# Macaron block: expert FFN, causal line-feature attention, expert FFN

A Trainium2 kernel in raw Bass, and a series of changes to it. Each change is traced through the code, then its result is given.

The residual `core.x` stays in SBUF while an expert FFN, an attention stage and a second expert FFN update it, and every engine runs its own program ordered by counting semaphores. In `lines`, eight blocks of 512 rows are normalised, turned, projected and made into fp16 query and key line features, which go to DRAM with the values. In `attend`, each of eight groups runs 40 units: the tensor engine writes score halves into three two-bank slots, the scalar engine exponentiates them into a ring of four `probs` slots, gpsimd masks the diagonal units, and the tensor engine sums the weighted values in `out_bank`. The vector engine copies each finished chunk out, divides it by its row sum and writes it to one half of `heads`. The tensor engine projects that into `proj_bank`, and the vector engine adds pairs of row tiles to `x`.

## The inputs

The reference program's inputs, by name, type and shape:

~~~text
L0_attn_x: float32 [2, 2048, 256]
L0_attn_W1_q: float32 [512, 64]
L0_attn_W2_q: float32 [512, 64]
L0_attn_W1_k: float32 [256, 64]
L0_attn_W2_k: float32 [256, 64]
L0_attn_W_v: float32 [256, 256]
L0_attn_b_v: float32 [256]
L0_attn_W_o: float32 [256, 256]
L0_attn_b_o: float32 [256]
L0_ffn_gate_w: float32 [16, 256]
L0_ffn_gate_b: float32 [16]
L0_ffn_We1: float32 [16, 256, 128]
L0_ffn_be1: float32 [16, 128]
L0_ffn_We2: float32 [16, 128, 256]
L0_ffn_be2: float32 [16, 256]
L0_ffn_We3: float32 [16, 256, 128]
L0_ffn_be3: float32 [16, 128]
L0_ffn_ws1: float32 [256, 256]
L0_ffn_bs1: float32 [256]
L0_ffn_ws2: float32 [256, 256]
L0_ffn_bs2: float32 [256]
L0_ffn_ws3: float32 [256, 256]
L0_ffn_bs3: float32 [256]
~~~

## The kernel

This version passes the check below. Parts that the changes do not touch are left out, as marked.

~~~python
from collections import namedtuple
from contextlib import ExitStack
import concourse.bass as bass
from concourse import mybir
FP32 = mybir.dt.float32
FP16 = mybir.dt.float16
BF16 = mybir.dt.bfloat16
I32 = mybir.dt.int32
ALU = mybir.AluOpType
ACT = mybir.ActivationFunctionType
AX = mybir.AxisListType.X
P = 128
BATCH, T, D = 2, 2048, 256
DC = D // P
TILES = BATCH * T // P
BT = 4
BLOCKS = TILES // BT
BW = BT * P
EPS = 1e-5
E, G, TOPK, INTER = 16, 4, 2, 128
SHARED = 2 * INTER
ROUND = 4
SLOT_TILES = -(-((TOPK * TILES * P + E * (P - 1)) // P) // ROUND) * ROUND
TO_WHOLE = 1.5 * 2.0 ** 23
LOWEST = -3.0e38
H, PL = 16, 6
DH = D // H
HG = 4
GROUPS = H // HG
HR = P // HG
QW = 512
QC = T // QW
KT = T // P
SCALE = 6.0 ** -0.5
def dma_rows(ap):
    return ap.rearrange("(n p) d -> p n d", p=P)
# ... lines 37 to 41 left out
def setup(nc, core, x_dram, ctx):
    sb = lambda name, shape, dt=FP32: ctx.enter_context(nc.sbuf_tensor(name, shape, dt))
# ... lines 44 to 55 left out
    core.banks = ctx.enter_context(nc.psum_tensor("banks", [P, 8, 512], FP32))
    core.bank = [core.banks[:, i, :] for i in range(8)]
    x_loaded = ring_semaphores(nc, "x_loaded", BLOCKS)
    with nc.Block() as block:
        filled = nc.alloc_semaphore(name="filled")
        @block.sync
        def _(sp):
            rows = dma_rows(x_dram.rearrange("b t d -> (b t) d"))
            for b in range(BLOCKS):
                sp.dma_start(core.x[:, b * BT:(b + 1) * BT, :], rows[:, b * BT:(b + 1) * BT, :]).then_inc(x_loaded[b], 16)
        @block.gpsimd
        def _(pool):
            pool.memset(core.ident[:], 0.0)
            pool.memset(core.ident16[:], 0.0)
            pool.memset(core.before[:], 1.0)
            pool.memset(core.ones[:], 1.0)
            pool.memset(core.lower4[:], 1.0).then_inc(filled, 1)
            pool.iota(core.falling[:], [[-1, E]], base=E, channel_multiplier=0, allow_small_or_imprecise_dtypes=True)
            pool.iota(core.full_tiles[:], [[P, TILES]], base=0, channel_multiplier=0, allow_small_or_imprecise_dtypes=True)
            pool.iota(core.row_id[:], [[1, P]], base=0, channel_multiplier=0, allow_small_or_imprecise_dtypes=True)
            pool.iota(core.part_id[:], [[0, 1]], base=0, channel_multiplier=1, allow_small_or_imprecise_dtypes=True)
            pool.iota(core.tile_of_pair[:], [[1, TILES], [0, TOPK]], base=0, channel_multiplier=0, allow_small_or_imprecise_dtypes=True)
            pool.iota(core.tile_id[:], [[1, SLOT_TILES]], base=0, channel_multiplier=0, allow_small_or_imprecise_dtypes=True)
            pool.wait_ge(filled, 1)
            for eye in (core.ident, core.ident16):
                pool.affine_select(out=eye[:], in_=eye[:], compare_op=ALU.not_equal, fill=1.0, base=0,
                                   pattern=[[-1, P]], channel_multiplier=1)
            pool.affine_select(out=core.before[:], in_=core.before[:], compare_op=ALU.is_gt, fill=0.0, base=0,
                               pattern=[[1, P]], channel_multiplier=-1)
            pool.affine_select(out=core.lower4[:], in_=core.lower4[:], compare_op=ALU.is_gt, fill=0.0, base=0,
                               pattern=[[1, G], [-1, G]], channel_multiplier=0)
# ... lines 87 to 90 left out
        def step(ins):
            n[0] += 1
            ins.then_inc(sem.stat_step, 1)
            dve.wait_ge(sem.stat_step, n[0])
# ... lines 95 to 120 left out
def semaphores(nc, tag, names):
    names = names.split()
    return namedtuple("Semaphores", names)(*[nc.alloc_semaphore(name=f"{tag}_{name}") for name in names])
def ring_semaphores(nc, name, n):
    return [nc.alloc_semaphore(name=f"{name}{k}") for k in range(n)]
def give_back(nc, *kinds):
    nc.clear_and_free_semaphores([one for kind in kinds for one in kind])
    nc.all_engine_barrier()
# ... lines 129 to 136 left out
def has_block(n, lag):
    return not isinstance(n, int) or 0 <= n - lag < BLOCKS
def after(n, first):
    return not isinstance(n, int) or n >= first
def ffn(nc, core, w, xn_rows, y_slots, tag, x_loaded=None, out=None):
    ctx = ExitStack()
    with ctx:
        sb = lambda name, shape, dt=FP32: ctx.enter_context(nc.sbuf_tensor(f"{tag}_{name}", shape, dt))
# ... lines 145 to 149 left out
        UP = DC * 2 * INTER + 2
# ... lines 151 to 157 left out
        PAIRS = TILES * TOPK
# ... lines 159 to 201 left out
        def tile(buf, t):
            return buf[:, bass.ds(t, 1), :].rearrange("p o d -> p (o d)")
# ... lines 204 to 215 left out
        def _(sp):
            sp.dma_start(gate_rows, w["gate_w"]).then_inc(sem.gate_loaded, 16)
            for n, name in enumerate(("bs1", "bs3")):
                sp.dma_start(bs_rows[2 * n:2 * n + 2, :], w[name].rearrange("(c p) -> c p", p=P)).then_inc(sem.gate_loaded, 16)
            for n, name in enumerate(("be1", "be3")):
                sp.dma_start(be_rows[n * E:(n + 1) * E, :], w[name]).then_inc(sem.gate_loaded, 16)
            sp.dma_start(gate_b[:], over_partitions(w["gate_b"], P, E)).then_inc(sem.gate_loaded, 16)
            sp.dma_start(bs2[:], over_partitions(w["bs2"], P, D)).then_inc(sem.gate_loaded, 16)
            sp.dma_start(ws13[:, :, 0:SHARED], w["ws1"].rearrange("(c p) f -> p c f", p=P)).then_inc(sem.shared_loaded, 16)
            sp.dma_start(ws13[:, :, SHARED:], w["ws3"].rearrange("(c p) f -> p c f", p=P)).then_inc(sem.shared_loaded, 16)
            sp.dma_start(ws2[:], w["ws2"].rearrange("(c p) d -> p c d", p=P)).then_inc(sem.shared_loaded, 16)
            def store_block(n, q, r):
                sp.wait_ge(sem.staged, n + 1)
                sp.dma_start(dma_rows(xn_rows)[:, bass.ds(n * BT, BT), :], stage[:, q, :, :]).then_inc(stage_stored[q], 16)
            block_steps(sp, store_block, 0)
            for c in range(DC):
                sp.dma_start(w_all[:, :, 2 * c * INTER:(2 * c + 1) * INTER], w["We1"][:, c * P:(c + 1) * P, :].rearrange("e p i -> p e i")
                             ).then_inc(sem.experts_loaded, 16)
                sp.dma_start(w_all[:, :, (2 * c + 1) * INTER:(2 * c + 2) * INTER], w["We3"][:, c * P:(c + 1) * P, :].rearrange("e p i -> p e i")
                             ).then_inc(sem.experts_loaded, 16)
            sp.dma_start(w_all[:, :, UP:UP + D], w["We2"].rearrange("e i d -> i e d")).then_inc(sem.experts_loaded, 16)
            sp.dma_start(w_all[:, :, UP + D:], over_partitions(w["be2"], P, E, D)).then_inc(sem.experts_loaded, 16)
            def store_rows(n, j, r):
                sp.wait_ge(sem.y_ready, n + 1)
                sp.dma_start(y_slots[bass.ds(n * P, P), :], y_rows[:, j, :]).then_inc(row_stored[j], 16)
            expert_steps(sp, store_rows, 0)
            for stored in row_stored:
                sp.wait_ge(stored, 16 * (SLOT_TILES // ROUND))
            if out is not None:
                rows = dma_rows(out.rearrange("b t d -> (b t) d"))
                for g in range(TILES // 8):
                    sp.wait_ge(sem.combined, 8 * (g + 1))
                    sp.dma_start(rows[:, g * 8:(g + 1) * 8, :], x[:, g * 8:(g + 1) * 8, :]).then_inc(sem.out_stored, 16)
                sp.wait_ge(sem.out_stored, 16 * (TILES // 8))
        TO_COUNTS, TO_TOKENS = 2, 3
        @block.tensor
        def _(pe):
# ... lines 253 to 258 left out
            def gate_step(n, q, r):
                if has_block(n, 0):
# ... lines 261 to 264 left out
                    for c in range(DC):
                        for j in range(BT):
                            last = pe.transpose(bank[c][:, j * P:(j + 1) * P], stage[:, q, j, c * P:(c + 1) * P], core.ident[:])
                    last.then_inc(sem.turned, 1)
                if has_block(n, 1):
                    pe.wait_ge(sem.xnt0_ready, n)
# ... lines 271 to 273 left out
                    for c in range(DC):
                        last = pe.matmul(bank[2][0:E, :], gate_t[:, c, :], xnt[:, c, bass.ds((n - 1) * BW, BW)],
                                         start=(c == 0), stop=(c == DC - 1))
                    last.then_inc(sem.logits_ready, 1)
                if has_block(n, 2):
                    pe.wait_ge(sem.logits_kept, n - 1)
                    if after(n, 3):
                        pe.wait_ge(sem.logits_stored, n - 2)
                    for j in range(BT):
                        last = pe.matmul(bank[3][:, j * E:(j + 1) * E], logits_t[:, j * P:(j + 1) * P], core.ident[0:E, 0:E], start=True, stop=True)
                    last.then_inc(sem.logits_turned, 1)
            block_steps(pe, gate_step, 2)
            def shared_down(i):
                pe.wait_ge(sem.prod_ready, i + 1)
                for j in range(BT):
# ... lines 289 to 293 left out
                    if j % 2:
                        last.then_inc(sem.down_ready, 1)
            def shared_up(i):
                for f in range(4):
# ... lines 298 to 302 left out
                    for c in range(DC):
                        last = pe.matmul(bank[f][:, :], ws13[:, c, f * P:(f + 1) * P], xnt[:, c, bass.ds(i * BW, BW)],
                                         start=(c == 0), stop=(c == DC - 1))
                    last.then_inc(sem.up_ready, 1)
            def shared_pairs(first, end):
                with pe.Fori(first, end) as k:
                    for q in range(2):
                        shared_up(k * 2 + q)
                        shared_down(k * 2 + q - 1)
            pe.wait_ge(sem.shared_loaded, 48)
            pe.wait_ge(sem.logits_stored, BLOCKS)
            shared_up(0)
            shared_up(1)
            shared_down(0)
            shared_pairs(1, TO_COUNTS)
            pe.wait_ge(sem.pairs_ready, 1)
            pe.matmul(bank[6][:, :], core.before[:], assigned[:], start=True, stop=True)
            pe.matmul(bank[7][:, :], core.ones[:], assigned[:], start=True, stop=True).then_inc(sem.counted, 1)
            shared_pairs(TO_COUNTS, TO_TOKENS)
            pe.wait_ge(sem.hot_ready, 1)
            for q in range(PAIRS):
                last = pe.matmul(bank[7][:, 0:2 * SLOT_TILES], row_hot[:, q, :], tile_hot[:, q, :, :].rearrange("p a s -> p (a s)"),
                                 start=(q == 0), stop=(q == PAIRS - 1))
            last.then_inc(sem.inverted, 1)
            shared_pairs(TO_TOKENS, BLOCKS // 2)
            shared_down(BLOCKS - 1)
            pe.wait_ge(sem.lin_ready, 2 * BLOCKS)
            pe.wait_ge(sem.z_ready, 2 * BLOCKS)
            def emit(n, j, r):
                if runs(n, 0):
                    pe.wait_ge(row_loaded[j], 16 * r + 16)
                    if after(n, 2):
                        pe.wait_ge(sem.rows_kept, n - 1)
                    for c in range(DC):
                        last = pe.transpose(bank[j % 2][:, c * P:(c + 1) * P], rows_in[:, j, c * P:(c + 1) * P], core.ident[:])
                    last.then_inc(sem.rows_turned, 1)
                if runs(n, 1):
                    at, m = (j - 1) % ROUND, (j - 1) % 2
# ... lines 341 to 344 left out
                    for f in range(2):
                        for c in range(DC):
                            col_at = (2 * c + f) * INTER
                            last = pe.matmul(bank[2 + m][:, f * P:(f + 1) * P], w_up[:, at, col_at:col_at + INTER],
                                             rows_t[:, m, c * P:(c + 1) * P], start=(c == 0), stop=(c == DC - 1))
                    last.then_inc(sem.up_done, 1)
                if runs(n, 2):
                    at, m = (j - 2) % ROUND, (j - 2) % 2
                    pe.wait_ge(sem.down_kept, n - 1)
                    pe.wait_ge(sem.prod_done, n - 1)
                    if after(n, 4):
                        pe.wait_ge(sem.y_ready, n - 3)
                    pe.matmul(bank[4 + m][:, 0:D], prod_t[:, m, :], w_down[:, at, 0:D], start=True, stop=True).then_inc(sem.y_done, 1)
            expert_steps(pe, emit, 2)
        @block.scalar
        def _(act):
# ... lines 361 to 365 left out
            def gate_step(n, q, r):
                if has_block(n, 0):
                    act.wait_ge(sem.turned, n + 1)
                    act.activation(xnt[:, 0, bass.ds(n * BW, BW)], bank[0][:, :], ACT.Copy).then_inc(sem.xnt0_ready, 1)
                if has_block(n, 1):
                    act.wait_ge(sem.logits_ready, n)
# ... lines 372 to 402 left out
            def emit(n, j, r):
# ... lines 404 to 413 left out
                if runs(n, 1):
# ... lines 415 to 417 left out
                    if after(n, 3):
                        act.wait_ge(sem.prod_done, n - 2)
                    act.activation(gated[:, m, :], bank[2 + m][:, 0:P], ACT.Silu, bias=w_up[:, at, UP - 2:UP - 1]).then_inc(sem.gated_ready, 1)
            expert_steps(act, emit, 1)
        @block.gpsimd
        def _(pool):
# ... lines 424 to 438 left out
            def shared_out(i):
                for j in range(2):
                    pool.wait_ge(sem.z_ready, 2 * i + j + 1)
                    pair = x[:, bass.ds(i * BT + 2 * j, 2), :].rearrange("p n d -> p (n d)")
                    pool.tensor_tensor(pair, pair, z_half[:, j, :], ALU.add).then_inc(sem.z_added, 1)
            pool.wait_ge(sem.bs2_added, BLOCKS)
            for stored in stage_stored:
# ... lines 446 to 470 left out
        def _(dve):
            norm_statistics(nc, dve, None, core, s, sem, x_loaded)
            logits = table[0].rearrange("p (t e) -> p t e", e=E)
            def gate_step(n, q, r):
                if has_block(n, 0):
# ... lines 476 to 478 left out
                    for j in range(BT):
                        t = n * BT + j
                        last = dve.tensor_scalar(stage[:, q, j, :], tile(x, t), s.mean[:, bass.ds(t, 1)], s.rstd[:, bass.ds(t, 1)],
                                                 ALU.subtract, ALU.mult)
                    last.then_inc(sem.staged, 1)
                if has_block(n, 1):
                    dve.wait_ge(sem.turned, n)
                    dve.tensor_copy(xnt[:, 1, bass.ds((n - 1) * BW, BW)], bank[1][:, :]).then_inc(sem.xnt1_ready, 1)
                if has_block(n, 3):
                    dve.wait_ge(sem.logits_turned, n - 2)
# ... lines 489 to 494 left out
            def step(ins):
                n[0] += 1
                ins.then_inc(sem.route_step, 1)
                dve.wait_ge(sem.route_step, n[0])
# ... lines 499 to 625 left out
def attention(nc, core, w, tag):
    q_dram = nc.dram_tensor(f"{tag}_q", (BLOCKS, GROUPS, P, BW), FP16, kind="Internal").ap()
    k_dram = nc.dram_tensor(f"{tag}_k", (BLOCKS, GROUPS, P, BW), FP16, kind="Internal").ap()
    v_dram = nc.dram_tensor(f"{tag}_v", (BLOCKS, GROUPS, BT, P, P), FP32, kind="Internal").ap()
    lines(nc, core, w, f"{tag}_lines", q_dram, k_dram, v_dram)
    attend(nc, core, w, f"{tag}_attend", q_dram, k_dram, v_dram)
def lines(nc, core, w, tag, q_dram, k_dram, v_dram):
    ctx = ExitStack()
    with ctx:
        sb = lambda name, shape, dt=FP32: ctx.enter_context(nc.sbuf_tensor(f"{tag}_{name}", shape, dt))
# ... lines 636 to 657 left out
        WEIGHTS = 16 * 10
        @block.sync
        def _(sp):
            heads = [(w["W1_q"], 0), (w["W2_q"], 64), (w["W1_k"], 128), (w["W2_k"], 192), (w["W_v"], 256)]
            for weight, at in heads:
                n = weight.shape[1]
                sp.dma_start(w_now[:, :, at:at + n], weight[0:D, :].rearrange("(c p) n -> p c n", p=P)).then_inc(sem.weights_loaded, 16)
            for weight, at in heads[0:2]:
                sp.dma_start(w_prev[:, :, at:at + 64], weight[D:2 * D, :].rearrange("(c p) n -> p c n", p=P)).then_inc(sem.weights_loaded, 16)
            sp.dma_start(w_o[:], w["W_o"].rearrange("(c p) n -> p c n", p=P)).then_inc(sem.weights_loaded, 16)
            sp.dma_start(b_v[:], w["b_v"].rearrange("(c p) -> p c", p=P), allow_slow_non_contiguous=True).then_inc(sem.weights_loaded, 16)
            sp.dma_start(b_o[:], over_partitions(w["b_o"], P, D)).then_inc(sem.weights_loaded, 16)
            def step(n, q, r):
                if has_block(n, 2):
                    sp.wait_ge(sem.q_ready, 2 * (n - 1))
                    sp.sem_inc(sem.store_turn, 1)
                    sp.dma_start(q_dram[bass.ds(n - 2, 1), :, :, :].rearrange("o g p n -> p (o g) n"), q_out[:]).then_inc(sem.q_stored, 16)
                    sp.wait_ge(sem.k_ready, 2 * (n - 1))
                    sp.sem_inc(sem.store_turn, 1)
                    sp.dma_start(k_dram[bass.ds(n - 2, 1), :, :, :].rearrange("o g p n -> p (o g) n"), k_out[:]).then_inc(sem.k_stored, 16)
                if has_block(n, 0):
                    sp.wait_ge(sem.value_ready, BT * n + BT)
                    for j in range(BT):
                        sp.dma_start(v_dram[bass.ds(n, 1), :, j, :, :].rearrange("o g p n -> p (o g) n"),
                                     v_out[:, q, j, :, :].rearrange("p (g h) r -> p g (h r)", g=GROUPS)).then_inc(v_stored[q], 16)
            block_steps(sp, step, 2)
            for stored in v_stored:
                sp.wait_ge(stored, 16 * BT * BLOCKS // 2)
            sp.wait_ge(sem.q_stored, 16 * BLOCKS)
            sp.wait_ge(sem.k_stored, 16 * BLOCKS)
        @block.gpsimd
        def _(pool):
            pool.memset(feats[:], 0.0)
            pool.memset(xt[:], 0.0)
            pool.memset(v_out[:], 1.0)
            pool.memset(goes_on[:], 1.0).then_inc(sem.filled, 1)
            pool.wait_ge(sem.filled, 1)
            pool.memset(goes_on[:, 0:BLOCKS:BLOCKS // BATCH], 0.0).then_inc(sem.filled, 1)
            pool.wait_ge(sem.b_ready, 1)
            def step(n, q, r):
                if has_block(n, 0):
                    pool.wait_ge(sem.staged, n + 1)
                    part = x[:, bass.ds(n * BT, BT), :]
                    pool.tensor_tensor(part, part, b_o[:].rearrange("p (o d) -> p o d", o=1).to_broadcast([P, BT, D]), ALU.add
                                       ).then_inc(sem.bo_added, 1)
                if has_block(n, 1):
                    pool.wait_ge(sem.points_ready, BT * n)
                    if after(n, 2):
                        pool.wait_ge(sem.squared, n - 1)
                    p1, p2 = points[:, 1 - q, :, 0, :, :], points[:, 1 - q, :, 1, :, :]
                    o = other[:].rearrange("p (a h) c -> p a h c", h=H)
                    spread = lambda ap, m: ap.to_broadcast([P, 2 * BT, H, m])
                    pool.tensor_tensor(o[:, :, :, 0:3], p1[:, :, :, 1:4], spread(p2[:, :, :, 0:1], 3), ALU.mult)
                    pool.tensor_tensor(o[:, :, :, 3:5], p1[:, :, :, 2:4], spread(p2[:, :, :, 1:2], 2), ALU.mult)
                    pool.tensor_tensor(o[:, :, :, 5:6], p1[:, :, :, 3:4], p2[:, :, :, 2:3], ALU.mult).then_inc(sem.other_ready, 1)
            block_steps(pool, step, 1)
        @block.tensor
        def _(pe):
            pe.wait_ge(sem.weights_loaded, WEIGHTS)
            pe.wait_ge(sem.b_wide, 1)
            for c in range(DC):
                last = pe.matmul(bank[2][:, 0:D], b_v_wide[:, c, :], w_o[:, c, :], start=(c == 0), stop=(c == DC - 1))
            last.then_inc(sem.b_projected, 1)
            pe.wait_ge(sem.filled, 2)
            pe.wait_ge(sem.b_ready, 1)
            def step(n, q, r):
                if has_block(n, 0):
# ... lines 725 to 727 left out
                    for c in range(DC):
                        for j in range(BT):
                            last = pe.transpose(bank[c][:, j * P:(j + 1) * P], stage[:, q, j, c * P:(c + 1) * P], core.ident[:])
                    last.then_inc(sem.turned, 1)
                if has_block(n, 2):
                    pe.wait_ge(sem.feats_ready, n - 1)
                    for side, first, signal in ((0, 6, sem.q_turned), (1, 4, sem.k_turned)):
                        if side == 0 and after(n, 3):
                            pe.wait_ge(sem.q_ready, 2 * (n - 2))
                        if side == 1:
                            pe.wait_ge(sem.value_ready, BT * (min(n, BLOCKS) if isinstance(n, int) else n))
                            if after(n, 3):
                                pe.wait_ge(sem.k_ready, 2 * (n - 2))
                        for g in range(GROUPS):
# ... lines 742 to 747 left out
                            if g % 2:
                                last.then_inc(signal, 1)
                if has_block(n, 0):
                    pe.wait_ge(sem.xt_ready, 2 * n + 2)
                    for j in range(BT):
# ... lines 753 to 758 left out
                        for c in range(DC):
                            pe.matmul(bank[2 + j][:, 0:P], xt[:, c, j * P:(j + 1) * P], w_prev[:, c, :], start=False, stop=False)
                        pe.matmul(bank[2 + j], now(1), w_now[:, 1, :], start=False, stop=True).then_inc(sem.projected, 1)
            block_steps(pe, step, 2)
        @block.scalar
        def _(act):
            norm_statistics(nc, None, act, core, s, sem)
            act.wait_ge(sem.filled, 2)
            def step(n, q, r):
                if has_block(n, 0):
                    act.wait_ge(sem.turned, n + 1)
                    act.activation(xt[:, :, 0:1], xt[:, :, BW:BW + 1], ACT.Copy, scale=goes_on[:, bass.ds(n, 1)]).then_inc(sem.edge_ready, 1)
                    act.wait_ge(sem.edge_ready, n + 1)
                    for c in range(DC):
                        act.activation(xt[:, c, 1:], bank[c], ACT.Copy).then_inc(sem.xt_ready, 1)
                if has_block(n, 2):
                    for buf, first, turned, stored, signal in ((q_out, 6, sem.q_turned, sem.q_stored, sem.q_ready),
                                                               (k_out, 4, sem.k_turned, sem.k_stored, sem.k_ready)):
                        if after(n, 3):
                            act.wait_ge(stored, 16 * (n - 2))
                        for g in range(2):
                            act.wait_ge(turned, 2 * (n - 2) + g + 1)
                            act.activation(buf[:, 2 * g:2 * g + 2, :].rearrange("p g n -> p (g n)"), bank[first + g].bitcast(FP16), ACT.Copy
                                           ).then_inc(signal, 1)
                if has_block(n, 1):
                    act.wait_ge(sem.squared, n)
                    act.activation(size[:], size[:], ACT.Sqrt).then_inc(sem.size_ready, 1)
                if has_block(n, 0):
                    if after(n, 2):
                        act.wait_ge(sem.other_ready, n - 1)
                        act.wait_ge(sem.squared, n - 1)
                        act.wait_ge(v_stored[q], 16 * BT * r)
                    for j in range(BT):
                        act.wait_ge(sem.projected, BT * n + j + 1)
                        act.activation(points[:, q, j:2 * BT:BT, :, :, :].rearrange("p a b h c -> p a (b h c)"),
                                       bank[2 + j][:, 0:2 * P].rearrange("p (a n) -> p a n", a=2), ACT.Copy).then_inc(sem.points_ready, 1)
                        act.activation(v_out[:, q, j, :, 0:DH], bank[2 + j][:, 2 * P:].rearrange("p (h d) -> p h d", h=H), ACT.Copy
                                       ).then_inc(sem.value_ready, 1)
            block_steps(act, step, 2)
        STEPS = 9
        @block.vector
        def _(dve):
            dve.wait_ge(sem.weights_loaded, WEIGHTS)
            dve.tensor_copy(b_v_wide[:], b_v[:].rearrange("p (c o) -> p c o", o=1).to_broadcast([P, DC, P])).then_inc(sem.b_wide, 1)
            norm_statistics(nc, dve, None, core, s, sem)
            dve.wait_ge(sem.b_projected, 1)
            dve.tensor_tensor(b_o[:], bank[2][:, 0:D], b_o[:], ALU.add).then_inc(sem.b_ready, 1)
            dve.wait_ge(sem.filled, 2)
            def step_block(n, q, r):
                if has_block(n, 0):
                    if after(n, 2):
                        dve.wait_ge(sem.turned, n - 1)
                    for j in range(BT):
                        t = n * BT + j
                        last = dve.tensor_scalar(stage[:, q, j, :], x[:, bass.ds(t, 1), :].rearrange("p o d -> p (o d)"),
                                                 s.mean[:, bass.ds(t, 1)], s.rstd[:, bass.ds(t, 1)], ALU.subtract, ALU.mult)
                    last.then_inc(sem.staged, 1)
                if has_block(n, 2):
                    make_lines(n - 1, q)
            def make_lines(n, ring):
                done = [0]
                def step(ins):
                    done[0] += 1
                    ins.then_inc(sem.line_step, 1)
                    dve.wait_ge(sem.line_step, (n - 1) * STEPS + done[0])
                dve.wait_ge(sem.points_ready, BT * n)
                if after(n, 2):
                    dve.wait_ge(sem.feats_ready, n - 1)
                p1, p2 = points[:, ring, :, 0, :, :], points[:, ring, :, 1, :, :]
                o = line[:].rearrange("p (a h) c -> p a h c", h=H)
                spread = lambda ap, m: ap.to_broadcast([P, 2 * BT, H, m])
                dve.tensor_tensor(o[:, :, :, 0:3], spread(p1[:, :, :, 0:1], 3), p2[:, :, :, 1:4], ALU.mult)
                dve.tensor_tensor(o[:, :, :, 3:5], spread(p1[:, :, :, 1:2], 2), p2[:, :, :, 2:4], ALU.mult)
                step(dve.tensor_tensor(o[:, :, :, 5:6], p1[:, :, :, 2:3], p2[:, :, :, 3:4], ALU.mult))
                dve.wait_ge(sem.other_ready, n)
                step(dve.tensor_tensor(line[:], line[:], other[:], ALU.subtract))
                step(dve.tensor_tensor(other[:], line[:], line[:], ALU.mult))
                dve.tensor_reduce(size[:], other[:], AX, ALU.add).then_inc(sem.squared, 1)
                dve.wait_ge(sem.size_ready, n)
                step(dve.tensor_scalar(size[:], size[:], 1e-12, None, ALU.max))
                step(dve.reciprocal(inverse[:], size[:]))
                step(dve.tensor_tensor(line[:], line[:], inverse[:].rearrange("p (n o) -> p n o", o=1)
                                       .to_broadcast([P, 2 * BT * H, PL]), ALU.mult))
                lq, lk = line[:, 0:BT * H, :], line[:, BT * H:, :]
                step(dve.tensor_scalar(lk[:, :, 1:5:3], lk[:, :, 1:5:3], -1.0, None, ALU.mult))
                if after(n, 2):
                    dve.wait_ge(sem.k_turned, 2 * (n - 1))
                twice = lambda ap: ap.rearrange("p n (o c) -> p n o c", o=1).to_broadcast([P, BT * H, 2, PL])
                lk = lk[:, :, ::-1]
                q_high = feats[:, 0, :, 0:2 * PL].rearrange("p n (a c) -> p n a c", a=2)
                q_low = feats[:, 0, :, 2 * PL:4 * PL].rearrange("p n (a c) -> p n a c", a=2)
                k_both = feats[:, 1, :, 0:4 * PL].rearrange("p n (a c) -> p n a c", a=2)
                k_high, k_low = k_both[:, :, :, 0:PL], k_both[:, :, :, PL:]
                step(dve.tensor_copy(q_high, twice(lq)))
                step(dve.tensor_copy(k_high, twice(lk)))
                dve.tensor_tensor(q_low, twice(lq), q_high, ALU.subtract)
                dve.tensor_tensor(k_low, twice(lk), k_high, ALU.subtract).then_inc(sem.feats_ready, 1)
                assert done[0] == STEPS
            block_steps(dve, step_block, 2)
    give_back(nc, sem, v_stored)
def attend(nc, core, w, tag, q_dram, k_dram, v_dram):
    ctx = ExitStack()
    with ctx:
        sb = lambda name, shape, dt=FP32: ctx.enter_context(nc.sbuf_tensor(f"{tag}_{name}", shape, dt))
        x, banks = core.x, core.banks
        SLOTS, RING, LAG = 3, 4, 2
        ALL = BATCH * GROUPS
        q_now = sb("q_now", [P, HG, T], FP16)
        k_now = sb("k_now", [P, T], FP16)
        v_now = sb("v_now", [P, KT, P])
        probs = sb("probs", [P, RING, HG, QW])
        w_o = sb("w_o", [P, GROUPS, D])
        sums, below = sb("sums", [P, QW]), sb("below", [P, QW])
        heads = sb("heads", [P, 2, QW])
        score = [banks[:, 2 * n:2 * n + 2, :] for n in range(SLOTS)]
        out_bank, proj_bank = banks[:, 6, :], banks[:, 7, :]
        sem = semaphores(nc, tag, "zeroed w_loaded mask_turn shuffle_turn load_turn scores_ready exp_done masked pv_done sums_kept chain_step heads_ready "
                    "proj_done proj_added")
        q_loaded, kv_loaded = ring_semaphores(nc, f"{tag}_q_loaded", QC), ring_semaphores(nc, f"{tag}_kv_loaded", QC)
        block = ctx.enter_context(nc.Block())
        per_chunk = QW // P
        units = [(qc, kt, max(0, kt - per_chunk * qc) * P) for qc in range(QC) for kt in range(per_chunk * (qc + 1))]
        U = len(units)
        last_of = [max(u for u, v in enumerate(units) if v[0] == qc) for qc in range(QC)]
        diagonal = [u for u, (qc, kt, _) in enumerate(units) if kt >= per_chunk * qc]
        project_at = {5: [(QC - 1, 0)], 6: [(QC - 1, 1)], 7: [(QC - 1, 2), (QC - 1, 3)], 10: [(0, 0)], 11: [(0, 1)], 12: [(0, 2)], 13: [(0, 3)],
                      18: [(1, 0)], 19: [(1, 1)], 20: [(1, 2)], 21: [(1, 3)], 30: [(2, 0)], 31: [(2, 1)], 32: [(2, 2)], 33: [(2, 3)]}
        turn = {3: 0, 0: 1, 1: 2, 2: 3}
        def projected_before(g, qc, j):
            return BT * (QC * g - 1 + turn[qc]) + j
        def added_before(g, qc, j):
            return BT // 2 * (QC * g - 1 + turn[qc]) + j // 2
        def batch_of(g):
            return g // GROUPS
        def groups(eng, emit, end=None):
            emit(0)
            with eng.Fori(1, end or ALL) as g:
                emit(g)
        def later(g):
            return not isinstance(g, int) or g > 0
        @block.sync
        def _(sp):
            sp.wait_ge(sem.zeroed, 1)
            for j in range(HG):
                sp.dma_start(w_o[j * HR:j * HR + DH, :, :], w["W_o"].rearrange("(g j d) n -> j d g n", j=HG, d=DH)[j]
                             ).then_inc(sem.w_loaded, 16)
            def load_q(g, m):
                i, gr = batch_of(g) * QC + m, g % GROUPS
                for j in range(HG):
                    rows = slice(j * HR, (j + 1) * HR)
                    sp.dma_start(q_now[rows, j, m * QW:(m + 1) * QW],
                                 q_dram[bass.ds(i, 1), bass.ds(gr, 1), rows, :].rearrange("o g p n -> p (o g n)")).then_inc(q_loaded[m], 16)
            def load_kv(g, m):
                i, gr = batch_of(g) * QC + m, g % GROUPS
                sp.dma_start(k_now[:, m * QW:(m + 1) * QW],
                             k_dram[bass.ds(i, 1), bass.ds(gr, 1), :, :].rearrange("o g p n -> p (o g n)")).then_inc(kv_loaded[m], 16)
                sp.dma_start(v_now[:, m * BT:(m + 1) * BT, :],
                             v_dram[bass.ds(i, 1), bass.ds(gr, 1), :, :, :].rearrange("o g t p n -> p (o g t) n")).then_inc(kv_loaded[m], 16)
            for m in range(QC):
                load_q(0, m)
                load_kv(0, m)
            with sp.Fori(0, ALL - 1) as g:
                for m in range(QC - 1):
                    sp.wait_ge(sem.scores_ready, 2 * (U * g + last_of[m] + 1))
                    sp.sem_inc(sem.load_turn, 1)
                    load_q(g + 1, m)
                for m in range(QC):
                    sp.wait_ge(sem.pv_done, U * g + last_of[QC - 2] + 1 + (m + 1) * BT)
                    sp.sem_inc(sem.load_turn, 1)
                    load_kv(g + 1, m)
                load_q(g + 1, QC - 1)
        @block.tensor
        def _(pe):
            def half_scores(g, u, half):
                qc, kt, c0 = units[u]
                hu = 2 * u + half
                if u == 0 or units[u - 1][0] != qc:
                    if half == 0:
                        pe.wait_ge(q_loaded[qc], 16 * HG * (g + 1))
                        pe.wait_ge(kv_loaded[qc], 32 * (g + 1))
                older = hu - SLOTS if hu >= SLOTS else max(h for h in range(-SLOTS, 0) if (h + 2 * U) % SLOTS == hu % SLOTS)
                if later(g) or older >= 0:
                    pe.wait_ge(sem.exp_done, 2 * U * g + older + 1)
                for j in range(2):
                    h = 2 * half + j
                    last = pe.matmul(score[hu % SLOTS][:, j, c0:QW], k_now[:, kt * P:(kt + 1) * P],
                                     q_now[:, h, qc * QW + c0:(qc + 1) * QW], start=True, stop=True)
                last.then_inc(sem.scores_ready, 1)
            def weigh(g, u):
                qc, kt, c0 = units[u]
                pe.wait_ge(sem.exp_done, 2 * (U * g + u + 1))
                if u in diagonal:
                    pe.wait_ge(sem.masked, len(diagonal) * g + diagonal.index(u) + 1)
                if kt == 0 and (later(g) or qc > 0):
                    pe.wait_ge(sem.sums_kept, QC * g + qc)
                for h in range(HG):
                    rows = slice(h * HR, (h + 1) * HR)
                    last = pe.matmul(out_bank[rows, c0:QW], v_now[:, kt, rows], probs[:, u % RING, h, c0:QW],
                                     start=(kt == 0), stop=(u == last_of[qc]))
                last.then_inc(sem.pv_done, 1)
            def project(g, qc, j):
                mine = g - 1 if qc == QC - 1 else g
                pe.wait_ge(sem.heads_ready, QC * mine + qc + 1)
                before = added_before(g, qc, j)
                if j % 2 == 0 and (not isinstance(before, int) or before > 0):
                    pe.wait_ge(sem.proj_added, before)
                pe.matmul(proj_bank[:, j % 2 * D:(j % 2 + 1) * D], heads[:, qc % 2, j * P:(j + 1) * P],
                          w_o[:, bass.ds(mine % GROUPS, 1), :].rearrange("p o d -> p (o d)"), start=True, stop=True).then_inc(sem.proj_done, 1)
            def step(g, u):
                half_scores(g, u, 0)
                if u >= LAG:
                    weigh(g, u - LAG)
                elif later(g):
                    weigh(g - 1, U + u - LAG)
                half_scores(g, u, 1)
                for qc, j in project_at.get(u, ()):
                    if qc < QC - 1 or later(g):
                        project(g, qc, j)
            def group(g):
                for u in range(U):
                    step(g, u)
            pe.wait_ge(sem.w_loaded, 16 * HG)
            groups(pe, group)
            for u in range(U - LAG, U):
                weigh(ALL - 1, u)
            for j in range(BT):
                project(ALL, QC - 1, j)
        @block.scalar
        def _(act):
            def group(g):
                for u, (qc, kt, c0) in enumerate(units):
                    for half in range(2):
                        hu = 2 * u + half
                        act.wait_ge(sem.scores_ready, 2 * U * g + hu + 1)
                        if half == 0 and (later(g) or u >= RING):
                            act.wait_ge(sem.pv_done, U * g + u - RING + 1)
                        act.activation(probs[:, u % RING, 2 * half:2 * half + 2, c0:QW], score[hu % SLOTS][:, :, c0:QW], ACT.Exp,
                                       scale=SCALE).then_inc(sem.exp_done, 1)
            groups(act, group)
        @block.gpsimd
        def _(pool):
            pool.memset(q_now[:], 0.0)
            pool.memset(w_o[:], 0.0).then_inc(sem.zeroed, 1)
            def group(g):
                for u in diagonal:
                    c0 = units[u][2]
                    pool.wait_ge(sem.exp_done, 2 * (U * g + u + 1))
                    pool.sem_inc(sem.mask_turn, 1)
                    part = probs[:, u % RING, :, c0:c0 + P]
                    pool.affine_select(out=part, in_=part, compare_op=ALU.is_ge, fill=0.0, base=0,
                                       pattern=[[0, HG], [1, P]], channel_multiplier=-1).then_inc(sem.masked, 1)
            groups(pool, group)
        @block.vector
        def _(dve):
            def keep(g, qc):
                dve.wait_ge(sem.pv_done, U * g + last_of[qc] + 1)
                if later(g) or qc > 0:
                    dve.wait_ge(sem.heads_ready, QC * g + qc)
                dve.tensor_copy(sums[:], out_bank).then_inc(sem.sums_kept, 1)
            def divide(g, qc):
                dve.wait_ge(sem.sums_kept, QC * g + qc + 1)
                dve.sem_inc(sem.shuffle_turn, 1)
                dve.stream_shuffle(below[:], sums[:], [DH] * HR).then_inc(sem.chain_step, 1)
                dve.wait_ge(sem.chain_step, 2 * (QC * g + qc) + 1)
                dve.reciprocal(below[:], below[:]).then_inc(sem.chain_step, 1)
                dve.wait_ge(sem.chain_step, 2 * (QC * g + qc) + 2)
                dve.tensor_tensor(heads[:, qc % 2, :], sums[:], below[:], ALU.mult).then_inc(sem.heads_ready, 1)
            def add(g, qc):
                mine = g - 1 if qc == QC - 1 else g
                for j in range(0, BT, 2):
                    dve.wait_ge(sem.proj_done, projected_before(g, qc, j) + 2)
                    pair = x[:, bass.ds(batch_of(mine) * KT + qc * BT + j, 2), :].rearrange("p n d -> p (n d)")
                    dve.tensor_tensor(pair, proj_bank, pair, ALU.add).then_inc(sem.proj_added, 1)
            def group(g):
                keep(g, 0)
                if later(g):
                    add(g, QC - 1)
                divide(g, 0)
                add(g, 0)
                for qc in range(1, QC - 1):
                    keep(g, qc)
                    divide(g, qc)
                    add(g, qc)
                keep(g, QC - 1)
                divide(g, QC - 1)
            groups(dve, group)
            add(ALL, QC - 1)
    give_back(nc, sem, q_loaded, kv_loaded)
FFN_NAMES = "gate_w gate_b We1 be1 We2 be2 We3 be3 ws1 bs1 ws2 bs2 ws3 bs3"
ATTN_NAMES = "W1_q W2_q W1_k W2_k W_v b_v W_o b_o"
def macaron(nc, d, out):
    w = {n: d[f"L0_ffn_{n}"] for n in FFN_NAMES.split()}
    a = {n: d[f"L0_attn_{n}"] for n in ATTN_NAMES.split()}
    xn_rows = nc.dram_tensor("xn_rows", (BATCH * T, D), FP32, kind="Internal").ap()
    y_slots = nc.dram_tensor("y_slots", (SLOT_TILES * P, D), FP32, kind="Internal").ap()
    core = Core()
    with ExitStack() as ctx:
        x_loaded = setup(nc, core, d["L0_attn_x"], ctx)
        ffn(nc, core, w, xn_rows, y_slots, "f1", x_loaded=x_loaded)
        attention(nc, core, a, "attn")
        ffn(nc, core, w, xn_rows, y_slots, "f2", out=out)
def kernel(**inputs):
# ... lines 1061 to 1065 left out
    for name, value in inputs.items():
        a = np.ascontiguousarray(value)
        arrays[name] = a
        d[name] = nc.dram_tensor(name, a.shape, mybir.dt.from_np(a.dtype), kind="ExternalInput").ap()
    out = nc.dram_tensor("out", (BATCH, T, D), FP32, kind="ExternalOutput").ap()
# ... lines 1071 to 1073 left out
~~~

## The check

Each version is built for the chip and then run in the instruction-level simulator with its race detector on. The run must end, and the outputs must be finite and agree with the reference within bounds. A version can fail by a data race (a PSUM bank conflict among them), a semaphore race, a deadlock, NaN or inf, wrong values, a read of memory that it has not written, or a refusal by the build. The simulator fills memory that was never written with NaN and refuses most reads of bytes that still belong to an earlier tile.

## Change 1, to the kernel above

~~~diff
--- before.py
+++ after.py
@@ -813,8 +813,8 @@
                         last = dve.tensor_scalar(stage[:, q, j, :], x[:, bass.ds(t, 1), :].rearrange("p o d -> p (o d)"),
                                                  s.mean[:, bass.ds(t, 1)], s.rstd[:, bass.ds(t, 1)], ALU.subtract, ALU.mult)
                     last.then_inc(sem.staged, 1)
-                if has_block(n, 2):
-                    make_lines(n - 1, q)
+                if has_block(n, 1):
+                    make_lines(n, 1 - q)
             def make_lines(n, ring):
                 done = [0]
                 def step(ins):
@@ -854,7 +854,7 @@
                 dve.tensor_tensor(q_low, twice(lq), q_high, ALU.subtract)
                 dve.tensor_tensor(k_low, twice(lk), k_high, ALU.subtract).then_inc(sem.feats_ready, 1)
                 assert done[0] == STEPS
-            block_steps(dve, step_block, 2)
+            block_steps(dve, step_block, 1)
     give_back(nc, sem, v_stored)
 def attend(nc, core, w, tag, q_dram, k_dram, v_dram):
     ctx = ExitStack()
@@ -881,13 +881,10 @@
         U = len(units)
         last_of = [max(u for u, v in enumerate(units) if v[0] == qc) for qc in range(QC)]
         diagonal = [u for u, (qc, kt, _) in enumerate(units) if kt >= per_chunk * qc]
-        project_at = {5: [(QC - 1, 0)], 6: [(QC - 1, 1)], 7: [(QC - 1, 2), (QC - 1, 3)], 10: [(0, 0)], 11: [(0, 1)], 12: [(0, 2)], 13: [(0, 3)],
-                      18: [(1, 0)], 19: [(1, 1)], 20: [(1, 2)], 21: [(1, 3)], 30: [(2, 0)], 31: [(2, 1)], 32: [(2, 2)], 33: [(2, 3)]}
+        project_at = {10: (3, 0), 11: (3, 1), 12: (0, 0), 13: (0, 1), 21: (1, 0), 22: (1, 1), 33: (2, 0), 34: (2, 1)}
         turn = {3: 0, 0: 1, 1: 2, 2: 3}
-        def projected_before(g, qc, j):
-            return BT * (QC * g - 1 + turn[qc]) + j
-        def added_before(g, qc, j):
-            return BT // 2 * (QC * g - 1 + turn[qc]) + j // 2
+        def projected_before(g, qc, half):
+            return 2 * (QC * g - 1 + turn[qc]) + half
         def batch_of(g):
             return g // GROUPS
         def groups(eng, emit, end=None):
@@ -956,24 +953,28 @@
                     last = pe.matmul(out_bank[rows, c0:QW], v_now[:, kt, rows], probs[:, u % RING, h, c0:QW],
                                      start=(kt == 0), stop=(u == last_of[qc]))
                 last.then_inc(sem.pv_done, 1)
-            def project(g, qc, j):
+            def project(g, qc, half):
                 mine = g - 1 if qc == QC - 1 else g
                 pe.wait_ge(sem.heads_ready, QC * mine + qc + 1)
-                before = added_before(g, qc, j)
-                if j % 2 == 0 and (not isinstance(before, int) or before > 0):
+                before = projected_before(g, qc, half)
+                if later(before):
                     pe.wait_ge(sem.proj_added, before)
-                pe.matmul(proj_bank[:, j % 2 * D:(j % 2 + 1) * D], heads[:, qc % 2, j * P:(j + 1) * P],
-                          w_o[:, bass.ds(mine % GROUPS, 1), :].rearrange("p o d -> p (o d)"), start=True, stop=True).then_inc(sem.proj_done, 1)
+                for j in range(2):
+                    at = (2 * half + j) * P
+                    last = pe.matmul(proj_bank[:, j * D:(j + 1) * D], heads[:, qc % 2, at:at + P],
+                                     w_o[:, bass.ds(mine % GROUPS, 1), :].rearrange("p o d -> p (o d)"), start=True, stop=True)
+                last.then_inc(sem.proj_done, 1)
             def step(g, u):
                 half_scores(g, u, 0)
+                half_scores(g, u, 1)
                 if u >= LAG:
                     weigh(g, u - LAG)
                 elif later(g):
                     weigh(g - 1, U + u - LAG)
-                half_scores(g, u, 1)
-                for qc, j in project_at.get(u, ()):
+                if u in project_at:
+                    qc, half = project_at[u]
                     if qc < QC - 1 or later(g):
-                        project(g, qc, j)
+                        project(g, qc, half)
             def group(g):
                 for u in range(U):
                     step(g, u)
@@ -981,8 +982,8 @@
             groups(pe, group)
             for u in range(U - LAG, U):
                 weigh(ALL - 1, u)
-            for j in range(BT):
-                project(ALL, QC - 1, j)
+            for half in range(2):
+                project(ALL, QC - 1, half)
         @block.scalar
         def _(act):
             def group(g):
@@ -1010,12 +1011,11 @@
             groups(pool, group)
         @block.vector
         def _(dve):
-            def keep(g, qc):
+            def chunk(g, qc):
                 dve.wait_ge(sem.pv_done, U * g + last_of[qc] + 1)
                 if later(g) or qc > 0:
                     dve.wait_ge(sem.heads_ready, QC * g + qc)
                 dve.tensor_copy(sums[:], out_bank).then_inc(sem.sums_kept, 1)
-            def divide(g, qc):
                 dve.wait_ge(sem.sums_kept, QC * g + qc + 1)
                 dve.sem_inc(sem.shuffle_turn, 1)
                 dve.stream_shuffle(below[:], sums[:], [DH] * HR).then_inc(sem.chain_step, 1)
@@ -1025,22 +1025,20 @@
                 dve.tensor_tensor(heads[:, qc % 2, :], sums[:], below[:], ALU.mult).then_inc(sem.heads_ready, 1)
             def add(g, qc):
                 mine = g - 1 if qc == QC - 1 else g
-                for j in range(0, BT, 2):
-                    dve.wait_ge(sem.proj_done, projected_before(g, qc, j) + 2)
-                    pair = x[:, bass.ds(batch_of(mine) * KT + qc * BT + j, 2), :].rearrange("p n d -> p (n d)")
+                for half in range(2):
+                    dve.wait_ge(sem.proj_done, projected_before(g, qc, half) + 1)
+                    t = batch_of(mine) * KT + qc * BT + 2 * half
+                    pair = x[:, bass.ds(t, 2), :].rearrange("p n d -> p (n d)")
                     dve.tensor_tensor(pair, proj_bank, pair, ALU.add).then_inc(sem.proj_added, 1)
             def group(g):
-                keep(g, 0)
+                chunk(g, 0)
                 if later(g):
                     add(g, QC - 1)
-                divide(g, 0)
                 add(g, 0)
                 for qc in range(1, QC - 1):
-                    keep(g, qc)
-                    divide(g, qc)
+                    chunk(g, qc)
                     add(g, qc)
-                keep(g, QC - 1)
-                divide(g, QC - 1)
+                chunk(g, QC - 1)
             groups(dve, group)
             add(ALL, QC - 1)
     give_back(nc, sem, q_loaded, kv_loaded)
~~~

The change runs make_lines one block behind staging instead of two, issues both half_scores before weigh, projects two row tiles per project call, and merges keep and divide into chunk. Two things are to be checked: whether make_lines reads the points ring half that holds block n - 1, with every wait satisfiable, and whether projected_before counts proj_done and proj_added as project and add raise them.

The scalar engine writes block n into `points[:, q, ...]`, and gpsimd reads block n - 1 as `points[:, 1 - q, ...]` behind `points_ready` at `BT * n`. `make_lines(n, 1 - q)` uses the same half and count. Its `other_ready` n needs `staged` n + 1 and `squared` n - 1, both raised earlier in the vector program. Its `size_ready` n and `k_turned` 2(n - 1) rest on `feats_ready` n - 1, from the previous `make_lines`. Each wait leads back to earlier work.

`project` raises `proj_done` once, on the second of two matmuls, which the Trainium skill (TensorE: Matmul & The Clock Gate) says complete in program order. `add` raises `proj_added` once per half, in the same chunk order 3, 0, 1, 2. Group 0 skips chunk 3 and makes 6; `projected_before(1, QC - 1, 0)` is 2 * 3 = 6. The final pair starts at 2 * 31 = 62 of 64.

With both score halves first, `half_scores` waits on exponentials of units up to u - 1, which need unit u - 5, weighed at step u - 3. Unit 12, weighed at step 14, needs `chunk(g, 1)` behind `add(g, 0)`, projected at steps 12 and 13; unit 24, at step 26, needs `chunk(g, 2)` behind `add(g, 1)`, projected at steps 21 and 22. Each half of `heads` is rewritten after the `add` of the chunk that it held.

Verdict: it passes the check.

Result: the version passed the check.

## Change 2, on top of change 1

~~~diff
--- before.py
+++ after.py
@@ -971,10 +971,11 @@
                     weigh(g, u - LAG)
                 elif later(g):
                     weigh(g - 1, U + u - LAG)
+                half_scores(g, u, 1)
                 if u in project_at:
-                    qc, half = project_at[u]
+                    qc, part = project_at[u]
                     if qc < QC - 1 or later(g):
-                        project(g, qc, half)
+                        project(g, qc, part)
             def group(g):
                 for u in range(U):
                     step(g, u)
@@ -1027,8 +1028,7 @@
                 mine = g - 1 if qc == QC - 1 else g
                 for half in range(2):
                     dve.wait_ge(sem.proj_done, projected_before(g, qc, half) + 1)
-                    t = batch_of(mine) * KT + qc * BT + 2 * half
-                    pair = x[:, bass.ds(t, 2), :].rearrange("p n d -> p (n d)")
+                    pair = x[:, bass.ds(batch_of(mine) * KT + qc * BT + 2 * half, 2), :].rearrange("p n d -> p (n d)")
                     dve.tensor_tensor(pair, proj_bank, pair, ALU.add).then_inc(sem.proj_added, 1)
             def group(g):
                 chunk(g, 0)
~~~

The change adds a half_scores(g, u, 1) call after weigh in step, renames a variable there, and writes the x slice in add as one expression. Two things are to be checked: whether scores_ready rises per unit exactly as often as the waits on it in the scalar and sync programs count, and whether pair in add covers the two row tiles whose projections proj_bank holds.

`half_scores` ends with `last.then_inc(sem.scores_ready, 1)`, and `step` now calls it three times per unit: half 0, half 1, and half 1 again after `weigh`. The scalar program waits for `2 * U * g + hu + 1` and the sync program for `2 * (U * g + last_of[m] + 1)`, both built on two per unit.

In unit 0 of group 0 `weigh` is skipped, so the repeat follows at once. There `hu` is 1, `older` is -1 and `later(0)` is false, so it has no `exp_done` wait. `scores_ready` may already be 2, which releases the Exp that reads `score[1]`, banks 2 and 3, while the repeat writes them. The Trainium skill (PSUM — Partial Sum Buffer) states that such a pair collides and the read can return wrong data. A second fault comes later: the sync program's count of 8 is reached in unit 2, before unit 3 has used query chunk 0.

In `add`, the slice still starts at `batch_of(mine) * KT + qc * BT + 2 * half` and spans two tiles, matching `at`.

Verdict: it fails with a data race.

Result: the version failed with a data race.

~~~text
PsumBankConflict: PSUM bank conflict (core 0): Activation READ(banks) and the earlier PE WRITE(banks) both use PSUM bank 2, partitions 0-31, and nothing orders them: the earlier instruction is PE instruction #1325 and engine Activation is only synchronized with PE instructions through #1324. Two engines may not access one 2048-byte PSUM bank within the same 32-partition quadrant at the same time, reads included and whether or not their bytes overlap (here partitions 0-127 on PE and 0-127 on Activation): the bank is one single-ported RAM per partition and the hardware does not arbitrate. On trn2 the NEFF runs to completion and NRT reports TRAINIUM_NC_ERROR_TYPE_PSUM_COLLISION (NRT_EXEC_COMPLETED_WITH_ERR, code 1004), a colliding read can return corrupted data and a colliding Activation or DVE write is mostly dropped; measured for every pairing of a PE write, an Activation read or write and a DVE read or write in one block, clean across quadrants and across banks. Order the two with a semaphore wait, or put them on different banks. (neuron-cc's scheduler fences such pairs, in a pass concourse does not run; Tile serializes the accesses to each PSUM bank.)
[cut]
~~~

## Change 3, to the kernel above

~~~diff
--- before.py
+++ after.py
@@ -881,8 +881,7 @@
         U = len(units)
         last_of = [max(u for u, v in enumerate(units) if v[0] == qc) for qc in range(QC)]
         diagonal = [u for u, (qc, kt, _) in enumerate(units) if kt >= per_chunk * qc]
-        project_at = {5: [(QC - 1, 0)], 6: [(QC - 1, 1)], 7: [(QC - 1, 2), (QC - 1, 3)], 10: [(0, 0)], 11: [(0, 1)], 12: [(0, 2)], 13: [(0, 3)],
-                      18: [(1, 0)], 19: [(1, 1)], 20: [(1, 2)], 21: [(1, 3)], 30: [(2, 0)], 31: [(2, 1)], 32: [(2, 2)], 33: [(2, 3)]}
+        project_at = {first + j: (qc, j) for qc, first in ((QC - 1, 5), (0, 9), (1, 19), (2, 31)) for j in range(BT)}
         turn = {3: 0, 0: 1, 1: 2, 2: 3}
         def projected_before(g, qc, j):
             return BT * (QC * g - 1 + turn[qc]) + j
@@ -944,18 +943,22 @@
                     last = pe.matmul(score[hu % SLOTS][:, j, c0:QW], k_now[:, kt * P:(kt + 1) * P],
                                      q_now[:, h, qc * QW + c0:(qc + 1) * QW], start=True, stop=True)
                 last.then_inc(sem.scores_ready, 1)
-            def weigh(g, u):
+            def weigh(g, u, half):
                 qc, kt, c0 = units[u]
-                pe.wait_ge(sem.exp_done, 2 * (U * g + u + 1))
-                if u in diagonal:
-                    pe.wait_ge(sem.masked, len(diagonal) * g + diagonal.index(u) + 1)
-                if kt == 0 and (later(g) or qc > 0):
-                    pe.wait_ge(sem.sums_kept, QC * g + qc)
+                if half == 0:
+                    pe.wait_ge(sem.exp_done, 2 * (U * g + u + 1))
+                    if u in diagonal:
+                        pe.wait_ge(sem.masked, len(diagonal) * g + diagonal.index(u) + 1)
+                    if kt == 0 and (later(g) or qc > 0):
+                        pe.wait_ge(sem.sums_kept, QC * g + qc)
+                middle = (c0 + QW) // 2
+                cols = slice(c0, middle) if half == 0 else slice(middle, QW)
                 for h in range(HG):
                     rows = slice(h * HR, (h + 1) * HR)
-                    last = pe.matmul(out_bank[rows, c0:QW], v_now[:, kt, rows], probs[:, u % RING, h, c0:QW],
-                                     start=(kt == 0), stop=(u == last_of[qc]))
-                last.then_inc(sem.pv_done, 1)
+                    last = pe.matmul(out_bank[rows, cols], v_now[:, kt, rows], probs[:, u % RING, h, cols],
+                                     start=(kt == 0 and half == 0), stop=(u == last_of[qc] and half == 1))
+                if half == 1:
+                    last.then_inc(sem.pv_done, 1)
             def project(g, qc, j):
                 mine = g - 1 if qc == QC - 1 else g
                 pe.wait_ge(sem.heads_ready, QC * mine + qc + 1)
@@ -965,13 +968,14 @@
                 pe.matmul(proj_bank[:, j % 2 * D:(j % 2 + 1) * D], heads[:, qc % 2, j * P:(j + 1) * P],
                           w_o[:, bass.ds(mine % GROUPS, 1), :].rearrange("p o d -> p (o d)"), start=True, stop=True).then_inc(sem.proj_done, 1)
             def step(g, u):
-                half_scores(g, u, 0)
-                if u >= LAG:
-                    weigh(g, u - LAG)
-                elif later(g):
-                    weigh(g - 1, U + u - LAG)
-                half_scores(g, u, 1)
-                for qc, j in project_at.get(u, ()):
+                for half in range(2):
+                    half_scores(g, u, half)
+                    if u >= LAG:
+                        weigh(g, u - LAG, half)
+                    elif later(g):
+                        weigh(g - 1, U + u - LAG, half)
+                if u in project_at:
+                    qc, j = project_at[u]
                     if qc < QC - 1 or later(g):
                         project(g, qc, j)
             def group(g):
@@ -980,7 +984,8 @@
             pe.wait_ge(sem.w_loaded, 16 * HG)
             groups(pe, group)
             for u in range(U - LAG, U):
-                weigh(ALL - 1, u)
+                for half in range(2):
+                    weigh(ALL - 1, u, half)
             for j in range(BT):
                 project(ALL, QC - 1, j)
         @block.scalar
@@ -1010,12 +1015,11 @@
             groups(pool, group)
         @block.vector
         def _(dve):
-            def keep(g, qc):
+            def chunk(g, qc):
                 dve.wait_ge(sem.pv_done, U * g + last_of[qc] + 1)
                 if later(g) or qc > 0:
                     dve.wait_ge(sem.heads_ready, QC * g + qc)
                 dve.tensor_copy(sums[:], out_bank).then_inc(sem.sums_kept, 1)
-            def divide(g, qc):
                 dve.wait_ge(sem.sums_kept, QC * g + qc + 1)
                 dve.sem_inc(sem.shuffle_turn, 1)
                 dve.stream_shuffle(below[:], sums[:], [DH] * HR).then_inc(sem.chain_step, 1)
@@ -1025,22 +1029,20 @@
                 dve.tensor_tensor(heads[:, qc % 2, :], sums[:], below[:], ALU.mult).then_inc(sem.heads_ready, 1)
             def add(g, qc):
                 mine = g - 1 if qc == QC - 1 else g
-                for j in range(0, BT, 2):
-                    dve.wait_ge(sem.proj_done, projected_before(g, qc, j) + 2)
-                    pair = x[:, bass.ds(batch_of(mine) * KT + qc * BT + j, 2), :].rearrange("p n d -> p (n d)")
+                for half in range(2):
+                    dve.wait_ge(sem.proj_done, projected_before(g, qc, half) + 1)
+                    t = batch_of(mine) * KT + qc * BT + 2 * half
+                    pair = x[:, bass.ds(t, 2), :].rearrange("p n d -> p (n d)")
                     dve.tensor_tensor(pair, proj_bank, pair, ALU.add).then_inc(sem.proj_added, 1)
             def group(g):
-                keep(g, 0)
+                chunk(g, 0)
                 if later(g):
                     add(g, QC - 1)
-                divide(g, 0)
                 add(g, 0)
                 for qc in range(1, QC - 1):
-                    keep(g, qc)
-                    divide(g, qc)
+                    chunk(g, qc)
                     add(g, qc)
-                keep(g, QC - 1)
-                divide(g, QC - 1)
+                chunk(g, QC - 1)
             groups(dve, group)
             add(ALL, QC - 1)
     give_back(nc, sem, q_loaded, kv_loaded)
~~~

The change splits weigh into two column halves interleaved with half_scores, schedules one project per listed step, merges keep and divide into chunk, and rewrites add over halves. Two things are to be checked: whether the start flags in weigh let both column halves of out_bank begin a fresh sum, and whether add's proj_done wait covers both projections that its read of proj_bank takes.

For `kt == 0`, `c0` is 0, so the halves are columns 0 to 255 and 256 to 511 of `out_bank`. `start=(kt == 0 and half == 0)` is set on four matmuls, one for each head's 32 rows. The Trainium skill (PSUM — Partial Sum Buffer) says such a matmul clears the written bits of the whole bank in the quadrants it writes. The half 1 matmuls therefore overwrite, later units add, and this place holds.

`project` writes 256 columns for one `j` and raises `proj_done` by 1; chunk 0 has its four at steps 9 to 12. In group 0, `add(0, 0)` with half 0 computes `projected_before` as 4 * (0 - 1 + 1) + 0 = 0 and waits for 1. It then reads all 512 columns of `proj_bank`. The projection with j = 1 writes columns 256 to 511 of that bank; being odd it has no `proj_added` wait, and `heads_ready` 1 is already met. Nothing orders this write against the read. Half 1 waits for 2 where 4 are needed, but follows in the vector program.

Verdict: it fails with a data race.

Result: the version failed with a data race.

~~~text
PsumBankConflict: PSUM bank conflict (core 0): DVE READ(banks) and the earlier PE WRITE(banks) both use PSUM bank 7, partitions 0-31, and nothing orders them: the earlier instruction is PE instruction #1438 and engine DVE is only synchronized with PE instructions through #1425. Two engines may not access one 2048-byte PSUM bank within the same 32-partition quadrant at the same time, reads included and whether or not their bytes overlap (here partitions 0-127 on PE and 0-127 on DVE): the bank is one single-ported RAM per partition and the hardware does not arbitrate. On trn2 the NEFF runs to completion and NRT reports TRAINIUM_NC_ERROR_TYPE_PSUM_COLLISION (NRT_EXEC_COMPLETED_WITH_ERR, code 1004), a colliding read can return corrupted data and a colliding Activation or DVE write is mostly dropped; measured for every pairing of a PE write, an Activation read or write and a DVE read or write in one block, clean across quadrants and across banks. Order the two with a semaphore wait, or put them on different banks. (neuron-cc's scheduler fences such pairs, in a pass concourse does not run; Tile serializes the accesses to each PSUM bank.)
[cut]
~~~

## Change 4, to the kernel above

~~~diff
--- before.py
+++ after.py
@@ -881,8 +881,7 @@
         U = len(units)
         last_of = [max(u for u, v in enumerate(units) if v[0] == qc) for qc in range(QC)]
         diagonal = [u for u, (qc, kt, _) in enumerate(units) if kt >= per_chunk * qc]
-        project_at = {5: [(QC - 1, 0)], 6: [(QC - 1, 1)], 7: [(QC - 1, 2), (QC - 1, 3)], 10: [(0, 0)], 11: [(0, 1)], 12: [(0, 2)], 13: [(0, 3)],
-                      18: [(1, 0)], 19: [(1, 1)], 20: [(1, 2)], 21: [(1, 3)], 30: [(2, 0)], 31: [(2, 1)], 32: [(2, 2)], 33: [(2, 3)]}
+        project_at = {first + j: (qc, j) for qc, first in ((QC - 1, 5), (0, 9), (1, 19), (2, 31)) for j in range(BT)}
         turn = {3: 0, 0: 1, 1: 2, 2: 3}
         def projected_before(g, qc, j):
             return BT * (QC * g - 1 + turn[qc]) + j
@@ -971,7 +970,8 @@
                 elif later(g):
                     weigh(g - 1, U + u - LAG)
                 half_scores(g, u, 1)
-                for qc, j in project_at.get(u, ()):
+                if u in project_at:
+                    qc, j = project_at[u]
                     if qc < QC - 1 or later(g):
                         project(g, qc, j)
             def group(g):
@@ -1010,12 +1010,11 @@
             groups(pool, group)
         @block.vector
         def _(dve):
-            def keep(g, qc):
+            def chunk(g, qc):
                 dve.wait_ge(sem.pv_done, U * g + last_of[qc] + 1)
                 if later(g) or qc > 0:
                     dve.wait_ge(sem.heads_ready, QC * g + qc)
                 dve.tensor_copy(sums[:], out_bank).then_inc(sem.sums_kept, 1)
-            def divide(g, qc):
                 dve.wait_ge(sem.sums_kept, QC * g + qc + 1)
                 dve.sem_inc(sem.shuffle_turn, 1)
                 dve.stream_shuffle(below[:], sums[:], [DH] * HR).then_inc(sem.chain_step, 1)
@@ -1030,17 +1029,14 @@
                     pair = x[:, bass.ds(batch_of(mine) * KT + qc * BT + j, 2), :].rearrange("p n d -> p (n d)")
                     dve.tensor_tensor(pair, proj_bank, pair, ALU.add).then_inc(sem.proj_added, 1)
             def group(g):
-                keep(g, 0)
+                chunk(g, 0)
                 if later(g):
                     add(g, QC - 1)
-                divide(g, 0)
                 add(g, 0)
                 for qc in range(1, QC - 1):
-                    keep(g, qc)
-                    divide(g, qc)
+                    chunk(g, qc)
                     add(g, qc)
-                keep(g, QC - 1)
-                divide(g, QC - 1)
+                chunk(g, QC - 1)
             groups(dve, group)
             add(ALL, QC - 1)
     give_back(nc, sem, q_loaded, kv_loaded)
~~~

The change generates project_at with one projection per listed step and merges keep and divide into chunk, so that add(g, QC - 1) follows the whole of chunk(g, 0). Two things are to be checked: whether every sums_kept and proj_added wait on the tensor engine can be met in the new order, and whether each half of heads is overwritten only after its four projections have read it.

`project_at` now holds chunk 3 of group g - 1 at steps 5 to 8, chunk 0 at 9 to 12, chunk 1 at 19 to 22 and chunk 2 at 31 to 34. `weigh(g, 4)` at step 6 needs `sums_kept` 4g + 1, from `chunk(g, 0)`, whose `pv_done` 40g + 4 comes at step 5. The projection at step 7 needs the first `proj_added` of `add(g, QC - 1)`, which follows `chunk(g, 0)` and takes the projections of steps 5 and 6. Unit 12, weighed at step 14, needs `chunk(g, 1)` behind `add(g, 0)`, projected by step 12. Unit 24, weighed at step 26, needs `chunk(g, 2)` behind `add(g, 1)`, projected by step 22. Unit 0 of the next group, weighed at its step 2, needs `chunk(g, QC - 1)` behind `add(g, 2)`, projected by step 34. Each wait rests on earlier steps.

`chunk` writes `heads[:, qc % 2, :]`, and the second wait of each `add` covers all four `proj_done` increments of its chunk. `add(g, QC - 1)` precedes `chunk(g, 1)`, `add(g, 0)` precedes `chunk(g, 2)`, `add(g, 1)` precedes `chunk(g, QC - 1)`, and `add(g, 2)` precedes the next group's `chunk` of 0. The early `chunk(g, 0)` writes half 0, while chunk 3 lies in half 1.

Verdict: it passes the check.

Result: the version passed the check.

## Change 5, on top of change 4

~~~diff
--- before.py
+++ after.py
@@ -318,7 +318,7 @@
             pe.wait_ge(sem.pairs_ready, 1)
             pe.matmul(bank[6][:, :], core.before[:], assigned[:], start=True, stop=True)
             pe.matmul(bank[7][:, :], core.ones[:], assigned[:], start=True, stop=True).then_inc(sem.counted, 1)
-            shared_pairs(TO_COUNTS, TO_TOKENS)
+            shared_pairs(1, TO_TOKENS)
             pe.wait_ge(sem.hot_ready, 1)
             for q in range(PAIRS):
                 last = pe.matmul(bank[7][:, 0:2 * SLOT_TILES], row_hot[:, q, :], tile_hot[:, q, :, :].rearrange("p a s -> p (a s)"),
~~~

The change makes the shared_pairs call that follows the counting matmuls start at 1 instead of TO_COUNTS. Two things are to be checked: whether the counts in bank[7] have been read before the row_hot matmuls write there, and whether the shared_pairs calls together run shared_up and shared_down for each block as often as the consumers of up_ready and down_ready expect.

The counting matmuls write `bank[6]` and `bank[7]` and raise `counted`; the `row_hot` matmuls write `bank[7]` behind `pe.wait_ge(sem.hot_ready, 1)`. The diff moves neither, and the call between them runs the same two functions as before, so this place stands as in the version it starts from.

With `TO_COUNTS, TO_TOKENS = 2, 3`, `shared_pairs(1, TO_COUNTS)` already runs k = 1: `shared_up(2)`, `shared_down(1)`, `shared_up(3)`, `shared_down(2)`. `shared_pairs(1, TO_TOKENS)` runs k = 1 again before k = 2. `shared_up` and `shared_down` are thus each called 10 times for 8 blocks, and `up_ready` reaches 40 instead of 32, `down_ready` 20 instead of 16.

When the repeat starts, `bank[0]` holds block 3's sums. The highest `prod_ready` waited for is 3, in `shared_down(2)`, covering blocks 0 to 2. `shared_up` takes only `i`, so a threshold for i = 2 was met before block 3 was computed. Its first matmul overwrites `bank[0]` with nothing ordering it after the read of block 3's sums. The surplus counts are a second fault, raised only behind this matmul.

Verdict: it fails with a data race.

Result: the version failed with a data race.

~~~text
PsumBankConflict: PSUM bank conflict (core 0): PE WRITE(banks) and the earlier Activation READ(banks) both use PSUM bank 0, partitions 0-31, and nothing orders them: the earlier instruction is Activation instruction #38 and engine PE is only synchronized with Activation instructions through #37. Two engines may not access one 2048-byte PSUM bank within the same 32-partition quadrant at the same time, reads included and whether or not their bytes overlap (here partitions 0-127 on Activation and 0-127 on PE): the bank is one single-ported RAM per partition and the hardware does not arbitrate. On trn2 the NEFF runs to completion and NRT reports TRAINIUM_NC_ERROR_TYPE_PSUM_COLLISION (NRT_EXEC_COMPLETED_WITH_ERR, code 1004), a colliding read can return corrupted data and a colliding Activation or DVE write is mostly dropped; measured for every pairing of a PE write, an Activation read or write and a DVE read or write in one block, clean across quadrants and across banks. Order the two with a semaphore wait, or put them on different banks. (neuron-cc's scheduler fences such pairs, in a pass concourse does not run; Tile serializes the accesses to each PSUM bank.)
[cut]
~~~
